# A change to a kernel

A Trainium2 kernel in raw Bass. Each change is traced through the code before it is run; then its result is given, and at the end why.

## The inputs

From the reference program:

~~~python
kernel_name = 'mk_xattn_seq_d1_seqx_r2_015b94'
~~~

The reference program's inputs, by name, type and shape:

~~~text
x: float32 [2, 2048, 640]
ctx_2048: float32 [2, 77, 1024]
L0_xattn_Wq: float32 [640, 640]
L0_xattn_Wk: float32 [640, 1024]
L0_xattn_Wv: float32 [640, 1024]
L0_xattn_Wk_ip: float32 [640, 1024]
L0_xattn_Wv_ip: float32 [640, 1024]
L0_xattn_Wo: float32 [640, 640]
L0_xattn_bo: float32 [640]
~~~

## The kernel

This version passes the check below. Parts that the changes do not touch are left out, as marked.

~~~python
import numpy as np
from contextlib import ExitStack
import concourse.bass as bass
from concourse import mybir
F32 = mybir.dt.float32
F32R = mybir.dt.float32r
F16 = mybir.dt.float16
ALU = mybir.AluOpType
ACT = mybir.ActivationFunctionType
AX_X = mybir.AxisListType.X
HEADS = 20
P = 128
TB = 512
def xattn_kernel(nc, x, ctx, wq, wk, wv, wo, bo, out):
    NB, _, G, _ = x.shape
    C = G * P
    HG = HEADS // G
    D = C // HEADS
    CC = ctx.shape[1]
    BL = ctx.shape[2]
    B = 2
    L = BL // B
    BPB = NB // B
    NU = NB * G
    TT = TB // P
    SCALE = float(D) ** -0.5
    TINY = 1e-30
    WARM_UP = 8
    RS = 3
    ROW_STEP = P // D
    DOWN = 2.0 ** -15
    X_TOPS, WQ_TOP, WO_TOP, V_TOP, TOPS = slice(0, G), G, G + 1, G + 2, G + 3
    def exists(t):
        return not isinstance(t, int) or 0 <= t < NB
    def shift(t, g, n):
        return t + (g + n) // G, (g + n) % G
    def nth(t, g):
        return t * G + g
    def slot_uses(t, g):
        return t * len(range(g % RS, G, RS)) + g // RS + 1
    def slot_before(t, g):
        back = next(n for n in range(1, 2 * G) if (g - n) % G % RS == g % RS)
        return shift(t, g, -back)
    def out_tiles(t, g):
        if isinstance(t, int):
            if (t, g) == (NB - 1, G - 2):
                return [(NB - 2, G - 3), (NB - 2, G - 2)]
            if (t, g) == (NB - 1, G - 1):
                return [(NB - 2, G - 1)]
            if t >= NB or (t, g) < (1, 1):
                return []
        return [(t - 1, g - 1) if g >= 1 else (t - 2, G - 1)]
    def filling(t, g):
        return isinstance(t, int) and t * G + g <= G
    def value_group(t, g):
        return (nth(t, g) + 1,) if isinstance(t, int) and -1 <= nth(t, g) < G - 1 else ()
    def query_group(t, g):
        return (nth(t, g) + 2,) if isinstance(t, int) and 0 <= nth(t, g) < G - 2 else ()
    def wo_chunks(t, g):
        return {0: (0, 1), G - 1: ()}.get(g, (g + 1,)) if isinstance(t, int) and t == 0 else ()
    def term_rows(term):
        return slice(1 + term, P, ROW_STEP)
    def is_last(t):
        return isinstance(t, int) and t == NB - 1
    def has_next(t):
        return not isinstance(t, int) or 0 <= t < NB - 1
    def x_split_at(t, g):
        return t + 1 if g == 2 and has_next(t) else None
    def wo_split_at(t, g):
        return {(0, 3): (0,), (0, 4): (1,), (1, 1): (2, 3), (1, 3): (4,)}.get((t, g), ()) if isinstance(t, int) else ()
    def x_in_half(t):
        return not isinstance(t, int) or t >= 2
    def o_in_half(t):
        return not isinstance(t, int) or t >= 1
    def from_step(first, t, g):
        return tuple(k for k in range(G) if isinstance(t, int) and nth(t, g) == first + k)
    def wq_again_at(t, g):
        return from_step(4, t, g)
    def wo_again_at(t, g):
        return from_step(7, t, g)
    def x_tops_at(t, g):
        if g == G - 1:
            return t + 2, (0, 1)
        return (t + 1, (2, 3, 4)) if g == 0 else (t + 1, ())
    def wq_top_at(t, g):
        return from_step(5, t, g)
    def wo_top_at(t, g):
        return from_step(7, t, g)
    def is_v_top(t, g):
        return isinstance(t, int) and (t, g) == (0, G - 1)
    def has_sums(t, g):
        if isinstance(t, int) and t < 3:
            return G <= nth(t, g) <= 2 * G + 2
        return g == 1 and has_next(t)
    def tops_before(t, g):
        if not isinstance(t, int) or t >= 3:
            return tops_before(2, G - 1) + G * (t - 2)
        total = 0
        for n in range(G - 1, nth(t, g)):
            at = n // G, n % G
            xt, chunks = x_tops_at(*at)
            total += (len(chunks) if xt >= 2 else 0) + len(wq_top_at(*at)) + len(wo_top_at(*at)) + is_v_top(*at)
        return total
    def sums_so_far(t, g):
        return nth(t, g) - G + 1 if isinstance(t, int) and t < 3 else G + 3 + t - 2
    def x_scaled_at(t, g):
        return t + 1 if g == 1 and has_next(t) and x_in_half(t + 1) else None
    def wq_half_high_at(t, g):
        return from_step(6, t, g)
    def wo_half_high_at(t, g):
        return {8: (0,), 9: (1,), 11: (2,), 12: (3,), 13: (4,)}.get(nth(t, g), ()) if isinstance(t, int) else ()
    def wq_half_low_at(t, g):
        return {6: (0,), 8: (1, 2), 9: (3,), 11: (4,)}.get(nth(t, g), ()) if isinstance(t, int) else ()
    def wo_half_low_at(t, g):
        return {9: (0, 1), 11: (2,), 13: (3, 4)}.get(nth(t, g), ()) if isinstance(t, int) else ()
    def attn_split_at(t, g):
        if isinstance(t, int) and (t, g) == (NB - 1, G - 1):
            return NB - 1, (0, 1, 2)
        if isinstance(t, int) and t == NB:
            return NB - 1, (3, 4) if g == 0 else ()
        return (t - 1, range(G)) if g == 0 and exists(t - 1) else (t, ())
    def run(engine, step, first, end):
        for g in (G - 2, G - 1):
            step(-1, g)
        for t in range(first):
            for g in range(G):
                step(t, g)
        with engine.Fori(first, end) as t:
            for g in range(G):
                step(t, g)
        for t in range(end, NB):
            for g in range(G):
                step(t, g)
        step(NB, 0)
    LOOP = (3, NB - 2)
    LOOP_PE = (BPB + 1, NB - 1)
    FIRST_DVE, FIRST_POOL = (0, 2), (1, 3, 4)
    SECOND_DVE = 4
    ON_DVE = len(FIRST_DVE) + 1
    LAST_DVE, LAST_POOL = (0,), (1, 2, 3, 4)
    with ExitStack() as stack:
        def sb(name, shape, dt, into=stack):
            return into.enter_context(nc.sbuf_tensor(name, shape, dt))
        def sem(name):
            return stack.enter_context(nc.semaphore(name))
        def sems(name, n):
            return [sem(f"{name}{i}") for i in range(n)]
        with ExitStack() as first_tiles:
            wq_hi = sb("wq_hi", [P, G, C], F32R, first_tiles)
        wq_16 = sb("wq_16", [P, G, 2, C], F16)
        with ExitStack() as start_up:
            wq_sb = sb("wq_sb", [P, G, C], F32, start_up)
        wq_lo = sb("wq_lo", [P, G, C], F32R)
        with ExitStack() as first_tile:
            wo_hi = sb("wo_hi", [P, G, C], F32R, first_tile)
        wo_16 = sb("wo_16", [P, G, 2, C], F16)
        with ExitStack() as start_up:
            wo_sb = sb("wo_sb", [P, G, C], F32, start_up)
        wo_lo = sb("wo_lo", [P, G, C], F32R)
        k_packed = sb("k_packed", [P, HG, G, BL], F32R)
        head_mask = sb("head_mask", [P, HG], F32)
        k_diag = sb("k_diag", [P, G, B, HG * L], F32R)
        v_hi = sb("v_hi", [L, B, C], F16)
        v_lo = sb("v_lo", [L, B, C], F16)
        v_scale = sb("v_scale", [P, G], F32)
        v_inv = sb("v_inv", [P, G], F32)
        bias = sb("bias", [P, G], F32)
        ident = sb("ident", [P, P], F32)
        ones = sb("ones", [L, D], F16)
        down = sb("down", [P, P], F32R)
        tops = sb("tops", [P, TOPS], F32R)
        sums = sb("sums", [P, TOPS], F32)
        x_sum, x_up = sb("x_sum", [P, 1], F32), sb("x_up", [P, 1], F32)
        wq_sum, wq_up = sb("wq_sum", [P, G], F32), sb("wq_up", [P, G], F32)
        wo_up, out_scale = sb("wo_up", [P, G], F32), sb("out_scale", [P, G], F32)
        v_sum, v_up, v_rel = sb("v_sum", [P, 1], F32), sb("v_up", [P, 1], F32), sb("v_rel", [P, G], F32)
        q_scale = sb("q_scale", [P, G], F32)
        x_f = sb("x_f", [P, G, TB], F32)
        with ExitStack() as first_tiles:
            x_hi = sb("x_hi", [P, G, TB], F32R, first_tiles)
        x_16 = sb("x_16", [P, G, 2, TB], F16)
        x_lo = sb("x_lo", [P, G, TB], F32R)
        q_hi = sb("q_hi", [P, RS, TB], F32R)
        q_lo = sb("q_lo", [P, RS, TB], F32R)
        q_packed = sb("q_packed", [P, RS, HG, TB], F32R)
        mx = sb("mx", [P, RS, HG, TT], F32)
        mxT = sb("mxT", [HG * TT, RS, P], F32R)
        with ExitStack() as start_up:
            wk_sb = sb("wk_sb", [P, CC, C], F32, start_up)
            k_hi = sb("k_hi", [P, G, BL], F32R, start_up)
            k_lo = sb("k_lo", [P, G, BL], F32R, start_up)
        p_f = sb("p_f", [L, HG, TB], F32)
        p_hi = sb("p_hi", [L, HG, TB], F16)
        p_lo = sb("p_lo", [L, HG, TB], F16)
        rden_t = sb("rden_t", [P, TB // D], F32)
        rden = sb("rden", [P, TB], F32)
        attn = sb("attn", [P, G, TB], F32)
        with ExitStack() as start_up:
            wv_sb = sb("wv_sb", [P, G, CC * P], F32, start_up)
            ctx_sb = sb("ctx_sb", [P, CC, BL], F32, start_up)
            vT = sb("vT", [P, BL], F32, start_up)
        with ExitStack() as first_tile:
            attn_hi = sb("attn_hi", [P, G, TB], F32R, first_tile)
        attn_16 = sb("attn_16", [P, G, 2, TB], F16)
        attn_lo = sb("attn_lo", [P, G, TB], F32R)
        x_res = sb("x_res", [P, RS, TB], F32)
        def bank(name):
            return stack.enter_context(nc.psum_tensor(name, [P, 512], F32))
        ps_q, ps_o, ps_pv, ps_den = bank("ps_q"), bank("ps_o"), bank("ps_pv"), bank("ps_den")
        ps_s = [bank("ps_s0"), bank("ps_s1")]
        ps_m = [bank("ps_m0"), bank("ps_m1")]
        ps_mT = ps_m[0][0:HG * TT, 512 - P:512]
        ps_k = [ps_s[0], ps_s[1], ps_pv, ps_den, ps_o]
        ps_v, ps_vt = ps_o[:, 0:BL], ps_o[0:L, 512 - B * P:512]
        ps_sum = ps_o[:, 0:TOPS]
        ps_last = [ps_q, ps_m[0], ps_m[1], ps_o, ps_s[0]]
        def out_bank(t, k):
            if is_last(t):
                return ps_last[k]
            return ps_q if isinstance(t, int) and (t, k) == (NB - 2, G - 2) else ps_o
        bias_in, ctx_in = sem("bias_in"), sems("ctx_in", CC // 2)
        wq_in, wo_in, x_in = sems("wq_in", G), sems("wo_in", G), sems("x_in", G)
        wk_in, wv_in = sems("wk_in", CC), sems("wv_in", G)
        kpack_in, q_cleared = sem("kpack_in"), sem("q_cleared")
        wq_hi_done, wq_lo_done = sem("wq_hi_done"), sem("wq_lo_done")
        wo_hi_done, wo_lo_done = sem("wo_hi_done"), sem("wo_lo_done")
        warm_ready = sem("warm_ready")
        zero_done, ident_done, mask_done, const_done = sem("zero_done"), sem("ident_done"), sem("mask_done"), sem("const_done")
        kproj_done, khi_done, klo_done, diag_done = sem("kproj_done"), sem("khi_done"), sem("klo_done"), sem("diag_done")
        vproj_done, vscale_done, vT_done = sem("vproj_done"), sem("vscale_done"), sem("vT_done")
        vtr_done, vhi_done, vlo_done = sem("vtr_done"), sem("vhi_done"), sem("vlo_done")
        xhi_done, xlo_dve, xlo_pool = sem("xhi_done"), sem("xlo_dve"), sem("xlo_pool")
        q_chunks, qhi_done, qlo_done = sem("q_chunks"), sem("qhi_done"), sem("qlo_done")
        pack_in = sems("pack_in", RS)
        PACK = 16 * (3 + 1)
        ms_done, max_done, mT_done, mT_copied = sem("ms_done"), sem("max_done"), sem("mT_done"), sem("mT_copied")
        s_done, pf_done, phi_done = sem("s_done"), sem("pf_done"), sem("phi_done")
        plo_done = sem("plo_done")
        pv_done, den_done, inv_done = sem("pv_done"), sem("den_done"), sem("inv_done")
        rden_done, norm_done = sem("rden_done"), sem("norm_done")
        ahi_done, alo_dve, alo_pool = sem("ahi_done"), sem("alo_dve"), sem("alo_pool")
        o_chunks, outs_done = sem("o_chunks"), sem("outs_done")
        res_in, out_in = sems("res_in", RS), sems("out_in", RS)
        last_done, last_in = sem("last_done"), sem("last_in")
        down_done, tops_done, sums_done, sums_read = sem("down_done"), sem("tops_done"), sem("sums_done"), sem("sums_read")
        x_up_step, w_scales, v_scales = sem("x_up_step"), sem("w_scales"), sem("v_scales")
        x_up_done, wq_up_done, wo_up_done = sem("x_up_done"), sem("wq_up_done"), sem("wo_up_done")
        qs_done, x_scaled = sem("qs_done"), sem("x_scaled")
        wq_scaled, wq_hi16, wq_lo16 = sem("wq_scaled"), sem("wq_hi16"), sem("wq_lo16")
        wo_scaled, wo_hi16, wo_lo16 = sem("wo_scaled"), sem("wo_hi16"), sem("wo_lo16")
        res_done, last_biased = sem("res_done"), sem("last_biased")
        block = stack.enter_context(nc.Block())
        @block.sync
        def _(sp):
            def load_x(t, chunks):
                for c in chunks:
                    if not isinstance(t, int) or t >= 1:
                        sp.wait_ge(q_chunks, G * nth(t - 1, 0) + c + 1)
                    src = NB - 1 if isinstance(t, int) and t == NB else t
                    sp.dma_start(x_f[:, c, :], x[src, :, c, :]).then_inc(x_in[c], 16)
            def load_w_again(w_sb, w, w_in, chunks_done, t, groups):
                for k in groups:
                    sp.wait_ge(chunks_done, G * (nth(t, k) + 1))
                    sp.dma_start(w_sb[:, k, :], w[:, k, :]).then_inc(w_in[k], 16)
            for c in range(CC):
                if c % 2 == 0:
                    sp.dma_start(ctx_sb[:, c:c + 2, :], ctx[:, c:c + 2, :]).then_inc(ctx_in[c // 2], 16)
                sp.dma_start(wk_sb[:, c, :], wk[:, c, :]).then_inc(wk_in[c], 16)
            def load_w(g):
                sp.dma_start(wq_sb[:, g, :], wq[:, g, :]).then_inc(wq_in[g], 16)
                if g == 0:
                    load_x(0, range(G))
                    sp.dma_start(bias[:, :], bo).then_inc(bias_in, 16)
                sp.dma_start(wv_sb[:, g, :], wv[:, g, :]).then_inc(wv_in[g], 16)
# ... lines 275 to 284 left out
            def load_max(t, g):
                sp.wait_ge(mT_copied, nth(t, g) + 1)
                sp.dma_start(q_packed[0:1, g % RS, :, :].bitcast(F32).rearrange("o i (a c) -> o (i a) c", c=P),
                             mxT[:, g % RS, :].bitcast(F32)).then_inc(pack_in[g % RS], 16)
            def pack_q(t, g):
                for terms, src, done in (((2, 0), q_hi, qhi_done), ((1,), q_lo, qlo_done)):
                    sp.wait_ge(done, nth(t, g) + 1)
                    for term in terms:
                        sp.dma_start(q_packed[term_rows(term), g % RS, :, :].bitcast(F32),
                                     src[:, g % RS, :].bitcast(F32)).then_inc(pack_in[g % RS], 16)
            def step(t, g):
# ... lines 296 to 301 left out
                if isinstance(t, int) and nth(t, g) in (-1, 0, 1):
                    load_x(1, {G - 1: (0, 1), 0: (2, 3), 1: (4,)}[g])
                if g == G - 2 and (not isinstance(t, int) or 0 <= t < NB - 1):
                    load_x(t + 2, range(G))
                for c in wo_chunks(t, g):
# ... lines 307 to 311 left out
        def _(pool):
# ... lines 313 to 324 left out
            def x_low(t, chunks):
                for c in chunks:
                    pool.wait_ge(xhi_done, G * t + c + 1)
                    if x_in_half(t):
                        nc.gpsimd.tensor_tensor(x_16[:, c, 1, :], x_f[:, c, :], x_16[:, c, 0, :],
                                                ALU.subtract).then_inc(xlo_pool, 1)
                        continue
                    nc.gpsimd.tensor_tensor(x_lo[:, c, :], x_f[:, c, :], x_hi[:, c, :].bitcast(F32),
                                            ALU.subtract).then_inc(xlo_pool, 1)
            def p_low(t, g, i):
                pool.wait_ge(phi_done, HG * nth(t, g) + i + 1)
                pool.wait_ge(pf_done, HG * nth(t, g) + i + 1)
                if exists(shift(t, g, -1)[0]):
                    pool.wait_ge(pv_done, nth(t, g))
                nc.gpsimd.tensor_tensor(p_lo[:, i, :], p_f[:, i, :], p_hi[:, i, :],
                                        ALU.subtract).then_inc(plo_done, 1)
            def attn_low(t, chunks):
                for c in chunks:
                    pool.wait_ge(ahi_done, G * t + c + 1)
                    if o_in_half(t):
                        nc.gpsimd.tensor_tensor(attn_16[:, c, 1, :], attn[:, c, :], attn_16[:, c, 0, :],
                                                ALU.subtract).then_inc(alo_pool, 1)
                        continue
                    nc.gpsimd.tensor_tensor(attn_lo[:, c, :], attn[:, c, :], attn_hi[:, c, :].bitcast(F32),
                                            ALU.subtract).then_inc(alo_pool, 1)
            x_low(0, FIRST_POOL)
            def wq_low(c):
                pool.wait_ge(wq_hi_done, c + 1)
                pool.wait_ge(wq_lo_done, c)
                nc.gpsimd.tensor_tensor(wq_lo[:, c, :], wq_sb[:, c, :], wq_hi[:, c, :].bitcast(F32),
                                        ALU.subtract).then_inc(wq_lo_done, 1)
            wq_low(1)
            def wo_low(c):
                pool.wait_ge(wo_hi_done, c + 1)
                nc.gpsimd.tensor_tensor(wo_lo[:, c, :], wo_sb[:, c, :], wo_hi[:, c, :].bitcast(F32),
                                        ALU.subtract).then_inc(wo_lo_done, 1)
            def w_half_low(groups, w_sb, w_16, hi, lo):
                for k in groups:
                    pool.wait_ge(hi, k + 1)
                    nc.gpsimd.tensor_tensor(w_16[:, k, 1, :], w_sb[:, k, :], w_16[:, k, 0, :],
                                            ALU.subtract).then_inc(lo, 1)
            def step(t, g):
                xt, (at, chunks) = x_split_at(t, g), attn_split_at(t, g)
                mine = [c for c in (LAST_POOL if is_last(at) else range(G)) if c in chunks]
                for c in query_group(t, g):
                    wq_low(c)
                if exists(t):
                    for i in range(HG):
                        p_low(t, g, i)
                attn_low(at, mine)
                if xt is not None:
                    x_low(xt, [c for c in range(G) if c != SECOND_DVE or not isinstance(xt, int) or xt != 1])
                for c in wo_split_at(t, g):
                    wo_low(c)
                w_half_low(wq_half_low_at(t, g), wq_sb, wq_16, wq_hi16, wq_lo16)
                w_half_low(wo_half_low_at(t, g), wo_sb, wo_16, wo_hi16, wo_lo16)
            run(pool, step, *LOOP)
        @block.scalar
        def _(act):
            def x_high(t, chunks):
                for c in chunks:
                    if exists(t - 1):
                        act.wait_ge(q_chunks, G * nth(t - 1, G - 1) + c + 1)
                    if x_in_half(t):
                        act.wait_ge(x_scaled, G * (t - 2) + c + 1)
                        nc.scalar.copy(x_16[:, c, 0, :], x_f[:, c, :]).then_inc(xhi_done, 1)
                        continue
                    act.wait_ge(x_in[c], 16 * (t + 1))
                    nc.scalar.copy(x_hi[:, c, :], x_f[:, c, :]).then_inc(xhi_done, 1)
            def x_scale(t):
                for c in range(G):
                    act.wait_ge(x_up_done, t - 1)
                    nc.scalar.mul(x_f[:, c, :], x_f[:, c, :], x_up[:, :]).then_inc(x_scaled, 1)
            def w_half_high(groups, w_sb, w_16, up, up_done, scaled, hi):
                for k in groups:
                    act.wait_ge(up_done, k + 1)
                    nc.scalar.mul(w_sb[:, k, :], w_sb[:, k, :], up[:, k:k + 1]).then_inc(scaled, 1)
                    act.wait_ge(scaled, k + 1)
                    nc.scalar.copy(w_16[:, k, 0, :], w_sb[:, k, :]).then_inc(hi, 1)
            def add_bias(t, k):
                act.wait_ge(res_in[k % RS], 16 * slot_uses(t, k))
                nc.scalar.add(x_res[:, k % RS, :], x_res[:, k % RS, :], bias[:, k:k + 1]).then_inc(res_done, 1)
            def add_last_bias(k):
                act.wait_ge(x_in[k], 16 * (NB + 1))
                nc.scalar.add(x_f[:, k, :], x_f[:, k, :], bias[:, k:k + 1]).then_inc(last_biased, 1)
            def start_k():
                for g in range(G):
                    act.wait_ge(kproj_done, g + 1)
                    nc.scalar.copy(k_hi[:, g, :], ps_k[g][:, 0:BL]).then_inc(khi_done, 1)
            def diagonal_k(b, heads):
                act.wait_ge(mask_done, 1)
                act.wait_ge(khi_done, G)
                for i in heads:
                    nc.scalar.mul(k_diag[:, :, b, L * i:L * (i + 1)],
                                  k_hi[:, :, L * b:L * (b + 1)].bitcast(F32),
                                  head_mask[:, i:i + 1]).then_inc(diag_done, 1)
            def w_high(w_in, w_sb, w_hi, done, chunks):
                for c in chunks:
                    act.wait_ge(w_in[c], 16)
                    nc.scalar.copy(w_hi[:, c, :], w_sb[:, c, :]).then_inc(done, 1)
            def v_high(g):
                act.wait_ge(vtr_done, B * (g + 1))
                nc.scalar.copy(v_hi[:, :, P * g:P * (g + 1)],
                               ps_vt.rearrange("l (b c) -> l b c", b=B)).then_inc(vhi_done, 1)
            def q_high(t, g):
                act.wait_ge(q_chunks, G * (nth(t, g) + 1))
                if exists(slot_before(t, g)[0]):
                    act.wait_ge(s_done, HG * (nth(*slot_before(t, g)) + 1))
                if x_in_half(t):
                    act.wait_ge(qs_done, nth(t - 2, g) + 1)
                    nc.scalar.mul(q_hi[:, g % RS, :], ps_q[:, :], q_scale[:, g:g + 1]).then_inc(qhi_done, 1)
                else:
                    nc.scalar.copy(q_hi[:, g % RS, :], ps_q[:, :]).then_inc(qhi_done, 1)
            def attn_high(t, chunks):
                for c in chunks:
                    act.wait_ge(norm_done, G * t + c + 1)
                    if exists(t - 1):
                        act.wait_ge(o_chunks, G * nth(t - 1, G - 1) + c + 1)
                    attn_high = attn_16[:, c, 0, :] if o_in_half(t) else attn_hi[:, c, :]
                    nc.scalar.copy(attn_high, attn[:, c, :]).then_inc(ahi_done, 1)
            def exponentials(t, g, i):
                act.wait_ge(s_done, HG * nth(t, g) + i + 1)
                if exists(shift(t, g, -1)[0]):
                    act.wait_ge(plo_done, HG * (nth(t, g) - 1) + i + 1)
                nc.scalar.activation(p_f[:, i, :], ps_s[i % 2][0:L, :], ACT.Exp,
                                     scale=SCALE).then_inc(pf_done, 1)
                if exists(shift(t, g, -1)[0]):
                    act.wait_ge(pv_done, nth(t, g))
                nc.scalar.activation(p_hi[:, i, :], ps_s[i % 2][0:L, :], ACT.Exp,
                                     scale=SCALE).then_inc(phi_done, 1)
            def copy_max(t, g):
                act.wait_ge(mT_done, nth(t, g) + 1)
                if exists(slot_before(t, g)[0]):
                    act.wait_ge(s_done, HG * (nth(*slot_before(t, g)) + 1))
                nc.scalar.copy(mxT[:, g % RS, :], ps_mT).then_inc(mT_copied, 1)
            def load_residual(t, k):
                if is_last(t):
                    return
                if exists(slot_before(t, k)[0]):
                    act.wait_ge(out_in[k % RS], 16 * slot_uses(*slot_before(t, k)))
                act.dma_start(x_res[:, k % RS, :], x[t, :, k, :]).then_inc(res_in[k % RS], 16)
            def store(t, k):
                act.wait_ge(outs_done, nth(t, k) + 1)
                if is_last(t):
                    act.dma_start(out[t, k], x_f[:, k, :]).then_inc(last_in, 16)
                    return
                act.dma_start(out[t, k], x_res[:, k % RS, :]).then_inc(out_in[k % RS], 16)
# ... lines 472 to 477 left out
            def step(t, g):
                xt, (at, chunks) = x_split_at(t, g), attn_split_at(t, g)
                for tile in out_tiles(t, g):
                    if o_in_half(tile[0]):
# ... lines 482 to 487 left out
                for tile in out_tiles(*shift(t, g, -1)):
                    store(*tile)
                attn_high(at, [c for c in (0, 1) if c in chunks])
                if exists(t):
                    exponentials(t, g, 2)
                for v in value_group(t, g) if exists(t) else ():
                    v_high(v)
                if exists(shift(t, g, 1)[0]):
                    copy_max(*shift(t, g, 1))
                for v in value_group(t, g) if not exists(t) else ():
                    v_high(v)
                if exists(t):
                    exponentials(t, g, 3)
                attn_high(at, [c for c in (2, 3) if c in chunks])
                for tile in out_tiles(*shift(t, g, 1)):
                    load_residual(*tile)
                attn_high(at, [c for c in (4,) if c in chunks])
                w_half_high(wq_half_high_at(t, g), wq_sb, wq_16, wq_up, wq_up_done, wq_scaled, wq_hi16)
                w_half_high(wo_half_high_at(t, g), wo_sb, wo_16, wo_up, wo_up_done, wo_scaled, wo_hi16)
                if x_scaled_at(t, g) is not None:
                    x_scale(x_scaled_at(t, g))
                if xt is not None:
                    x_high(xt, range(0, 4))
                if exists(shift(t, g, 2)[0]):
                    q_high(*shift(t, g, 2))
                if xt is not None:
                    x_high(xt, (4,))
                w_high(wq_in, wq_sb, wq_hi, wq_hi_done, query_group(*shift(t, g, 1)))
                if isinstance(t, int) and t == 0 and g <= 1:
# ... lines 517 to 521 left out
            for i in range(RS):
                act.wait_ge(out_in[i], 16 * (NB - 1) * len(range(i, G, RS)))
            act.wait_ge(last_in, 16 * G)
        @block.vector
        def _(dve):
            def start_k():
                for g in range(G):
                    dve.wait_ge(khi_done, g + 1)
                    nc.vector.tensor_tensor(k_lo[:, g, :], ps_k[g][:, 0:BL], k_hi[:, g, :].bitcast(F32),
                                            ALU.subtract).then_inc(klo_done, 1)
            def wq_low(chunks):
                for c in chunks:
                    dve.wait_ge(wq_hi_done, c + 1)
                    nc.vector.tensor_tensor(wq_lo[:, c, :], wq_sb[:, c, :],
                                            wq_hi[:, c, :].bitcast(F32), ALU.subtract).then_inc(wq_lo_done, 1)
            def scale_v(g):
                dve.wait_ge(vproj_done, g + 1)
                nc.vector.tensor_reduce(v_scale[:, g:g + 1], ps_v, AX_X, ALU.max,
                                        apply_absolute_value=True).then_inc(vscale_done, 1)
                dve.wait_ge(vscale_done, 3 * g + 1)
                nc.vector.tensor_scalar(v_scale[:, g:g + 1], v_scale[:, g:g + 1], TINY, None,
                                        ALU.max).then_inc(vscale_done, 1)
                dve.wait_ge(vscale_done, 3 * g + 2)
                nc.vector.reciprocal(v_inv[:, g:g + 1], v_scale[:, g:g + 1]).then_inc(vscale_done, 1)
                dve.wait_ge(vscale_done, 3 * g + 3)
                nc.vector.tensor_scalar(vT[:, :], ps_v, v_inv[:, g:g + 1], None, ALU.mult).then_inc(vT_done, 1)
            def v_low(g):
                dve.wait_ge(vhi_done, g + 1)
                nc.vector.tensor_tensor(v_lo[:, :, P * g:P * (g + 1)], ps_vt.rearrange("l (b c) -> l b c", b=B),
                                        v_hi[:, :, P * g:P * (g + 1)], ALU.subtract).then_inc(vlo_done, 1)
            def x_low(t, chunks):
                for c in chunks:
                    dve.wait_ge(xhi_done, G * t + c + 1)
                    nc.vector.tensor_tensor(x_lo[:, c, :], x_f[:, c, :], x_hi[:, c, :].bitcast(F32),
                                            ALU.subtract).then_inc(xlo_dve, 1)
            def q_low(t, g):
                dve.wait_ge(qhi_done, nth(t, g) + 1)
                if x_in_half(t):
                    nc.vector.scalar_tensor_tensor(q_lo[:, g % RS, :], ps_q[:, :], q_scale[:, g:g + 1],
                                                   q_hi[:, g % RS, :].bitcast(F32),
                                                   ALU.mult, ALU.subtract).then_inc(qlo_done, 1)
                    return
                nc.vector.tensor_tensor(q_lo[:, g % RS, :], ps_q[:, :], q_hi[:, g % RS, :].bitcast(F32),
                                        ALU.subtract).then_inc(qlo_done, 1)
            def reduce_max(t, g, tt):
                dve.wait_ge(ms_done, TT * nth(t, g) + tt + 1)
                if exists(slot_before(t, g)[0]):
                    dve.wait_ge(mT_done, nth(*slot_before(t, g)) + 1)
                nc.vector.tensor_reduce(mx[:, g % RS, :, tt],
                                        ps_m[tt % 2][:, 0:HG * L].rearrange("p (h k) -> p h k", k=L),
                                        AX_X, ALU.max).then_inc(max_done, 1)
            def invert_den(t, g):
                dve.wait_ge(pv_done, nth(t, g) + 1)
                nc.vector.transpose(rden[:, :], ps_den[:, :]).then_inc(den_done, 1)
                dve.wait_ge(den_done, nth(t, g) + 1)
                nc.vector.reciprocal(rden_t[:, :], rden[:, 0:TB:D]).then_inc(inv_done, 1)
                dve.wait_ge(inv_done, nth(t, g) + 1)
                nc.vector.transpose(rden[:, :], rden_t[:, :].unsqueeze(2).to_broadcast([P, TB // D, D])
                                    ).then_inc(rden_done, 1)
            def normalise(t, g):
                dve.wait_ge(rden_done, nth(t, g) + 1)
                if exists(t - 1):
                    dve.wait_ge(alo_pool, G * (t - 1) + g + 1)
                scale = v_rel if o_in_half(t) else v_scale
                nc.vector.scalar_tensor_tensor(attn[:, g, :], ps_pv[:, :], scale[:, g:g + 1], rden[:, :],
                                               ALU.mult, ALU.mult).then_inc(norm_done, 1)
            def attn_low(t, c):
                dve.wait_ge(ahi_done, G * t + c + 1)
                nc.vector.tensor_tensor(attn_16[:, c, 1, :], attn[:, c, :], attn_16[:, c, 0, :],
                                        ALU.subtract).then_inc(alo_dve, 1)
# ... lines 592 to 609 left out
            def largest(col, src, **flags):
                nc.vector.tensor_reduce(tops[:, col:col + 1], src, AX_X, ALU.max, **flags).then_inc(tops_done, 1)
            def find_tops(t, g):
                if is_v_top(t, g):
                    dve.wait_ge(down_done, 2)
                    dve.wait_ge(vscale_done, 3 * G)
                    largest(V_TOP, v_scale[:, :])
                xt, chunks = x_tops_at(t, g)
                if exists(xt) and x_in_half(xt):
                    for c in chunks:
                        dve.wait_ge(x_in[c], 16 * (xt + 1))
                        largest(c, x_f[:, c, :], apply_absolute_value=True)
                for k in wq_top_at(t, g):
                    dve.wait_ge(wq_in[k], 32)
                    largest(WQ_TOP, wq_sb[:, k, :], apply_absolute_value=True)
                for k in wo_top_at(t, g):
                    dve.wait_ge(wo_in[k], 32)
                    largest(WO_TOP, wo_sb[:, k, :], apply_absolute_value=True)
            def read_sums(t, g):
                dve.wait_ge(sums_done, sums_so_far(t, g))
                nc.vector.tensor_scalar(sums[:, :], ps_sum, TINY, None, ALU.max).then_inc(sums_read, 1)
            def set_scales(t, g):
                dve.wait_ge(sums_read, sums_so_far(t, g))
                if is_v_top(*shift(t, g, -1)):
                    nc.vector.tensor_copy(v_sum[:, :], sums[:, V_TOP:V_TOP + 1]).then_inc(v_scales, 1)
                    nc.vector.reciprocal(v_up[:, :], sums[:, V_TOP:V_TOP + 1]).then_inc(v_scales, 1)
                    dve.wait_ge(v_scales, 2)
                    nc.vector.tensor_scalar(v_rel[:, :], v_scale[:, :], v_up[:, :], None, ALU.mult).then_inc(v_scales, 1)
                    dve.wait_ge(v_scales, 3)
                if x_scaled_at(t, g) is not None:
                    if x_in_half(t):
                        dve.wait_ge(qs_done, nth(t - 2, G - 1) + 1)
                    nc.vector.tensor_reduce(x_sum[:, :], sums[:, X_TOPS], AX_X, ALU.max).then_inc(x_up_step, 1)
                    dve.wait_ge(x_up_step, t)
                    nc.vector.reciprocal(x_up[:, :], x_sum[:, :]).then_inc(x_up_done, 1)
                for k in wq_top_at(*shift(t, g, -1)):
                    nc.vector.tensor_copy(wq_sum[:, k:k + 1], sums[:, WQ_TOP:WQ_TOP + 1]).then_inc(w_scales, 1)
                    nc.vector.reciprocal(wq_up[:, k:k + 1], sums[:, WQ_TOP:WQ_TOP + 1]).then_inc(wq_up_done, 1)
                for k in wo_top_at(*shift(t, g, -1)):
                    nc.vector.tensor_scalar(out_scale[:, k:k + 1], sums[:, WO_TOP:WO_TOP + 1], v_sum[:, :], None,
                                            ALU.mult).then_inc(w_scales, 1)
                    nc.vector.reciprocal(wo_up[:, k:k + 1], sums[:, WO_TOP:WO_TOP + 1]).then_inc(wo_up_done, 1)
            def set_q_scale(t, g):
                if isinstance(t, int) and t == 2:
                    dve.wait_ge(wq_up_done, g + 1)
                    dve.wait_ge(w_scales, {0: 1, 1: 2, 2: 4, 3: 6, 4: 8}[g])
                nc.vector.tensor_scalar(q_scale[:, g:g + 1], wq_sum[:, g:g + 1], x_sum[:, :], None,
                                        ALU.mult).then_inc(qs_done, 1)
            nc.vector.memset(v_hi[:, 0, 0:TB], 1.0).then_inc(warm_ready, 1)
            dve.wait_ge(ident_done, 1)
            nc.vector.tensor_reduce(head_mask[:, :], ident[:, :].rearrange("p (d i) -> p i d", i=HG),
                                    AX_X, ALU.max).then_inc(mask_done, 1)
            wq_low((0,))
            x_low(0, FIRST_DVE)
            start_k()
            dve.wait_ge(bias_in, 16)
            def step(t, g):
                at, chunks = attn_split_at(t, g)
                last_t, last_g = shift(t, g, -1)
                if has_sums(t, g):
                    read_sums(t, g)
                if exists(shift(t, g, 1)[0]):
                    reduce_max(*shift(t, g, 1), 0)
                    reduce_max(*shift(t, g, 1), 1)
                for v in value_group(t, g) if exists(t) else ():
                    scale_v(v)
                if isinstance(t, int) and (t, g) == (0, 3):
                    x_low(1, (SECOND_DVE,))
                if exists(shift(t, g, 1)[0]):
                    reduce_max(*shift(t, g, 1), 2)
                    reduce_max(*shift(t, g, 1), 3)
                for v in value_group(t, g) if not exists(t) else ():
                    scale_v(v)
                for v in value_group(t, g):
                    v_low(v)
                if exists(shift(t, g, 3)[0]) and x_in_half(shift(t, g, 3)[0]):
                    set_q_scale(*shift(t, g, 3))
                if has_sums(t, g):
                    set_scales(t, g)
                if exists(last_t):
                    invert_den(last_t, last_g)
                    normalise(last_t, last_g)
                for c in LAST_DVE:
                    if is_last(at) and c in chunks:
                        attn_low(at, c)
                for tile in out_tiles(t, g):
                    finish_out(*tile)
                find_tops(t, g)
                if exists(shift(t, g, 2)[0]):
                    q_low(*shift(t, g, 2))
            run(dve, step, *LOOP)
            for k in range(G):
                finish_out(NB - 1, k)
        @block.tensor
        def _(pe):
            def warm_up():
                pe.wait_ge(warm_ready, 1)
                for _ in range(WARM_UP):
                    nc.tensor.matmul(ps_q[:, :], v_hi[:, 0, 0:P], v_hi[:, 0, 0:TB], start=True, stop=True)
            def start_k():
                for c in range(CC):
                    pe.wait_ge(ctx_in[c // 2], 16)
                    pe.wait_ge(wk_in[c], 16)
                    for g in range(G):
                        last = nc.tensor.matmul(ps_k[g][:, 0:BL], wk_sb[:, c, P * g:P * (g + 1)], ctx_sb[:, c, :],
                                                start=(c == 0), stop=(c == CC - 1))
                        if c == CC - 1:
                            last.then_inc(kproj_done, 1)
            def project_v(g, chunks):
                if g == 0:
                    pe.wait_ge(klo_done, G)
                else:
                    pe.wait_ge(vlo_done, g)
                pe.wait_ge(wv_in[g], 16)
                for c in chunks:
                    last = nc.tensor.matmul(ps_v, wv_sb[:, g, P * c:P * (c + 1)], ctx_sb[:, c, :],
                                            start=(c == 0), stop=(c == CC - 1))
                if CC - 1 in chunks:
                    last.then_inc(vproj_done, 1)
            def transpose_v(g):
                pe.wait_ge(ident_done, 1)
                pe.wait_ge(vT_done, g + 1)
                for b in range(B):
                    nc.tensor.transpose(ps_vt[:, P * b:P * (b + 1)], vT[:, L * b:L * (b + 1)],
                                        ident[:, :]).then_inc(vtr_done, 1)
            def halves(w_16, a_16):
                return w_16[:, :, 0, :], w_16[:, :, 1, :], a_16[:, :, 0, :], a_16[:, :, 1, :]
            def sum_tops(t, g):
                pe.wait_ge(tops_done, tops_before(t, g))
                if isinstance(t, int) and nth(t, g) == G:
                    pe.wait_ge(down_done, 2)
                    pe.wait_ge(vlo_done, G)
                tiles = out_tiles(t, g)
                if tiles and exists(shift(*tiles[0], -1)[0]):
                    pe.wait_ge(outs_done, nth(*tiles[0]))
                nc.tensor.matmul(ps_sum, down[:, :], tops[:, :], start=True, stop=True).then_inc(sums_done, 1)
            def project(ps, w_hi, w_lo, a_hi, a_lo, k, chunks, ready, done):
                for c in chunks:
                    ready(c)
                    for n, (w, a) in enumerate(((w_hi, a_hi), (w_lo, a_hi), (w_hi, a_lo))):
                        last = nc.tensor.matmul(ps[:, :], w[:, k, P * c:P * (c + 1)], a[:, c, :],
                                                start=(c == 0 and n == 0), stop=(c == G - 1 and n == 2))
                    last.then_inc(done, 1)
            def wait_x(t, c):
                pe.wait_ge(xhi_done, G * t + c + 1)
                if isinstance(t, int) and t == 0 and c in FIRST_DVE:
                    pe.wait_ge(xlo_dve, FIRST_DVE.index(c) + 1)
                elif isinstance(t, int) and t == 0:
                    pe.wait_ge(xlo_pool, FIRST_POOL.index(c) + 1)
                elif isinstance(t, int) and (t, c) == (1, SECOND_DVE):
                    pe.wait_ge(xlo_dve, ON_DVE)
                elif isinstance(t, int) and t == 1:
                    pe.wait_ge(xlo_pool, len(FIRST_POOL) + c + 1)
                else:
                    pe.wait_ge(xlo_pool, G * t + c + 1 - ON_DVE)
            def wait_attn(t, c):
                pe.wait_ge(ahi_done, G * t + c + 1)
                if is_last(t) and c in LAST_DVE:
                    pe.wait_ge(alo_dve, LAST_DVE.index(c) + 1)
                elif is_last(t):
                    pe.wait_ge(alo_pool, G * t + LAST_POOL.index(c) + 1)
                else:
                    pe.wait_ge(alo_pool, G * t + c + 1)
            def project_q(t, g, chunks):
                def ready(c):
                    if isinstance(t, int) and t == 0 and c == 0:
                        pe.wait_ge(wq_hi_done, g + 1)
                        pe.wait_ge(wq_lo_done, g + 1)
                    if isinstance(t, int) and t == 2 and c == 0:
                        pe.wait_ge(wq_lo16, g + 1)
                    if g == 0:
                        wait_x(t, c)
                if 0 in chunks and exists(shift(t, g, -1)[0]):
                    pe.wait_ge(qlo_done, nth(t, g))
                operands = halves(wq_16, x_16) if x_in_half(t) else (wq_hi, wq_lo, x_hi, x_lo)
                project(ps_q, *operands, g, chunks, ready, q_chunks)
            def max_scores(t, g, tt, b):
                if tt == 0:
                    pe.wait_ge(qhi_done, nth(t, g) + 1)
                if tt >= 2:
                    pe.wait_ge(max_done, TT * nth(t, g) + tt - 1)
                elif exists(shift(t, g, -1)[0]):
                    pe.wait_ge(max_done, TT * (nth(t, g) - 1) + tt + 3)
                    pe.wait_ge(mT_copied, nth(t, g))
                nc.tensor.matmul(ps_m[tt % 2][:, 0:HG * L], q_hi[:, g % RS, P * tt:P * (tt + 1)],
                                 k_diag[:, g, b, :], start=True, stop=True).then_inc(ms_done, 1)
            def transpose_max(t, g):
                pe.wait_ge(max_done, TT * (nth(t, g) + 1))
                nc.tensor.transpose(ps_mT, mx[:, g % RS, :, :].rearrange("p i t -> p (i t)"),
                                    ident[:, :]).then_inc(mT_done, 1)
            def scores(t, g, i, b):
                if i == 0:
                    pe.wait_ge(pack_in[g % RS], PACK * slot_uses(t, g))
                if i >= 2 or exists(shift(t, g, -1)[0]):
                    pe.wait_ge(phi_done, HG * nth(t, g) + i - 1)
                nc.tensor.matmul(ps_s[i % 2][0:L, :], k_packed[:, i, g, L * b:L * (b + 1)],
                                 q_packed[:, g % RS, i, :], start=True, stop=True).then_inc(s_done, 1)
            def values(t, g, b):
                def attend(v, p, **flags):
                    for i in range(HG):
                        nc.tensor.matmul(ps_pv[D * i:D * (i + 1), :], v[:, b, P * g + D * i:P * g + D * (i + 1)],
                                         p[:, i, :], tile_position=(0, D * i), **flags)
                def add_up(p, **flags):
                    for i in range(HG):
                        last = nc.tensor.matmul(ps_den[D * i:D * (i + 1), :], ones[:, :], p[:, i, :],
                                                tile_position=(0, D * i), **flags)
                    return last
                pe.wait_ge(phi_done, HG * (nth(t, g) + 1))
                if exists(shift(t, g, -1)[0]):
                    pe.wait_ge(norm_done, nth(t, g))
                attend(v_hi, p_hi, start=True, stop=False)
                attend(v_lo, p_hi, start=False, stop=False)
                add_up(p_hi, start=True, stop=False)
                pe.wait_ge(plo_done, HG * (nth(t, g) + 1))
                attend(v_hi, p_lo, start=False, stop=True)
                add_up(p_lo, start=False, stop=True).then_inc(pv_done, 1)
            def project_out(t, k, chunks):
                def ready(c):
                    if isinstance(t, int) and t == 0 and c == 0:
                        pe.wait_ge(wo_hi_done, k + 1)
                        pe.wait_ge(wo_lo_done, k + 1)
                    if isinstance(t, int) and t == 1 and c == 0:
                        pe.wait_ge(wo_lo16, k + 1)
                    if k == 0:
                        wait_attn(t, c)
                if chunks[0] == 0 and out_bank(t, k) is ps_q:
                    pe.wait_ge(qlo_done, NU)
                elif chunks[0] == 0 and exists(shift(t, k, -1)[0]):
                    pe.wait_ge(outs_done, nth(t, k))
                operands = halves(wo_16, attn_16) if o_in_half(t) else (wo_hi, wo_lo, attn_hi, attn_lo)
                project(out_bank(t, k), *operands, k, chunks, ready, o_chunks)
            def last_tiles(c):
                w_hi, w_lo, a_hi, a_lo = halves(wo_16, attn_16)
                wait_attn(NB - 1, c)
                for k in range(G):
                    if c == 0 and k == 0:
                        pe.wait_ge(outs_done, nth(NB - 2, G - 1))
                    if c == 0 and k == 1:
                        pe.wait_ge(max_done, TT * NU)
                        pe.wait_ge(mT_copied, NU)
                    if c == 0 and k == 3:
                        pe.wait_ge(outs_done, nth(NB - 1, 0))
                    if c == 0 and k == 4:
                        pe.wait_ge(phi_done, HG * NU)
                    for n, (w, a) in enumerate(((w_hi, a_hi), (w_lo, a_hi), (w_hi, a_lo))):
                        last = nc.tensor.matmul(ps_last[k][:, :], w[:, k, P * c:P * (c + 1)], a[:, c, :],
                                                start=(c == 0 and n == 0), stop=(c == G - 1 and n == 2))
                    if c == G - 1:
                        last.then_inc(last_done, 1)
            warm_up()
            start_k()
            def batch(t):
                return t // BPB if isinstance(t, int) else B - 1
            def fill(t, g):
                max_t, max_g = shift(t, g, 1)
                last_t, last_g = shift(t, g, -1)
                query = shift(t, g, 2)
                if (t, g) == (-1, G - 2):
                    project_q(*query, range(G))
                    return
                if (t, g) == (-1, G - 1):
                    project_v(0, range(0, CC // 2))
                    pe.wait_ge(diag_done, HG)
                    max_scores(max_t, max_g, 0, batch(max_t))
                    max_scores(max_t, max_g, 1, batch(max_t))
                    project_v(0, range(CC // 2, CC))
                    max_scores(max_t, max_g, 2, batch(max_t))
                    max_scores(max_t, max_g, 3, batch(max_t))
                    project_q(*query, (0,))
                    transpose_max(max_t, max_g)
                    project_q(*query, (1,))
                    transpose_v(0)
                    project_q(*query, range(2, G))
                    return
                for v in value_group(t, g):
                    project_v(v, range(CC))
                if value_group(t, g):
                    max_scores(max_t, max_g, 0, batch(max_t))
                    max_scores(max_t, max_g, 1, batch(max_t))
                if (t, g) == (0, 0):
                    pe.wait_ge(kpack_in, 16 * 3)
                    pe.wait_ge(const_done, 2)
                if exists(t):
                    scores(t, g, 0, batch(t))
                    scores(t, g, 1, batch(t))
                if exists(last_t):
                    pe.wait_ge(vlo_done, nth(t, g))
                    values(last_t, last_g, batch(last_t))
                if has_sums(t, g):
                    sum_tops(t, g)
                if not value_group(t, g):
                    max_scores(max_t, max_g, 0, batch(max_t))
                    max_scores(max_t, max_g, 1, batch(max_t))
                project_q(*query, (0,))
                max_scores(max_t, max_g, 2, batch(max_t))
                max_scores(max_t, max_g, 3, batch(max_t))
                scores(t, g, 2, batch(t))
                for v in value_group(t, g):
                    transpose_v(v)
                if not exists(last_t):
                    project_q(*query, (1,))
                scores(t, g, 3, batch(t))
                if exists(last_t):
                    project_q(*query, (1,))
                transpose_max(max_t, max_g)
                project_q(*query, range(2, G))
            def step(t, g):
                max_t, max_g = shift(t, g, 1)
                last_t, last_g = shift(t, g, -1)
                tiles = out_tiles(t, g)
                if filling(t, g):
                    fill(t, g)
                    return
                if isinstance(t, int) and (t, g) == (1, 1):
                    pe.wait_ge(diag_done, HG * B)
                values(last_t, last_g, batch(last_t))
                if exists(t):
                    scores(t, g, 0, batch(t))
                    scores(t, g, 1, batch(t))
                if has_sums(t, g):
                    sum_tops(t, g)
                if exists(max_t):
                    max_scores(max_t, max_g, 0, batch(max_t))
                    max_scores(max_t, max_g, 1, batch(max_t))
                if has_sums(t, g):
                    pe.wait_ge(sums_read, sums_so_far(t, g))
                if tiles:
                    project_out(*tiles[0], (0, 1))
                if exists(max_t):
                    max_scores(max_t, max_g, 2, batch(max_t))
# ... lines 940 to 960 left out
def kernel(x, ctx_2048, L0_xattn_Wq, L0_xattn_Wk, L0_xattn_Wv, L0_xattn_Wk_ip, L0_xattn_Wv_ip, L0_xattn_Wo,
# ... lines 962 to 965 left out
    _, L, CC = ctx_2048.shape
    G = C // P
    NB = Bn * S // TB
    def w_layout(w):
        w = np.asarray(w)
        return np.ascontiguousarray(w.reshape(w.shape[0], -1, P).transpose(2, 1, 0))
    def heads_inside(w):
        w = np.asarray(w)
        return w.reshape(G, P * HEADS // C, C // HEADS, -1).transpose(0, 2, 1, 3).reshape(w.shape)
    def by_group(w):
        w = w_layout(w)
        return np.ascontiguousarray(w.reshape(P, -1, G, P).transpose(0, 2, 1, 3).reshape(P, G, -1))
# ... lines 978 to 985 left out
    }
    nc = bacc.Bacc("TRN2", target_bir_lowering=False, num_devices=1)
    aps = [nc.dram_tensor(f"in_{n}", a.shape, mybir.dt.from_np(a.dtype), kind="ExternalInput").ap()
           for n, a in arrays.items()]
    out = nc.dram_tensor("out", (NB, G, P, TB), F32, kind="ExternalOutput").ap()
# ... lines 991 to 995 left out
~~~

## The check

Each version is built for the chip and then run in the instruction-level simulator with its race detector on. The run must end, and the outputs must be finite and agree with the reference within bounds. A version can fail by a data race, a semaphore race, a deadlock, NaN or inf, wrong values, a read of memory that it has not written, or a refusal by the build. The simulator fills memory that was never written with NaN and refuses most reads of bytes that still belong to an earlier tile.

## Change 1, to the kernel above

~~~diff
--- before.py
+++ after.py
@@ -69,13 +69,13 @@
     def wo_split_at(t, g):
         return {(0, 3): (0,), (0, 4): (1,), (1, 1): (2, 3), (1, 3): (4,)}.get((t, g), ()) if isinstance(t, int) else ()
     def x_in_half(t):
-        return not isinstance(t, int) or t >= 2
+        return False
     def o_in_half(t):
         return not isinstance(t, int) or t >= 1
     def from_step(first, t, g):
         return tuple(k for k in range(G) if isinstance(t, int) and nth(t, g) == first + k)
     def wq_again_at(t, g):
-        return from_step(4, t, g)
+        return ()
     def wo_again_at(t, g):
         return from_step(7, t, g)
     def x_tops_at(t, g):
@@ -83,7 +83,7 @@
             return t + 2, (0, 1)
         return (t + 1, (2, 3, 4)) if g == 0 else (t + 1, ())
     def wq_top_at(t, g):
-        return from_step(5, t, g)
+        return ()
     def wo_top_at(t, g):
         return from_step(7, t, g)
     def is_v_top(t, g):
@@ -91,7 +91,7 @@
     def has_sums(t, g):
         if isinstance(t, int) and t < 3:
             return G <= nth(t, g) <= 2 * G + 2
-        return g == 1 and has_next(t)
+        return False
     def tops_before(t, g):
         if not isinstance(t, int) or t >= 3:
             return tops_before(2, G - 1) + G * (t - 2)
@@ -99,18 +99,18 @@
         for n in range(G - 1, nth(t, g)):
             at = n // G, n % G
             xt, chunks = x_tops_at(*at)
-            total += (len(chunks) if xt >= 2 else 0) + len(wq_top_at(*at)) + len(wo_top_at(*at)) + is_v_top(*at)
+            total += (len(chunks) if x_in_half(xt) else 0) + len(wq_top_at(*at)) + len(wo_top_at(*at)) + is_v_top(*at)
         return total
     def sums_so_far(t, g):
         return nth(t, g) - G + 1 if isinstance(t, int) and t < 3 else G + 3 + t - 2
     def x_scaled_at(t, g):
         return t + 1 if g == 1 and has_next(t) and x_in_half(t + 1) else None
     def wq_half_high_at(t, g):
-        return from_step(6, t, g)
+        return ()
     def wo_half_high_at(t, g):
         return {8: (0,), 9: (1,), 11: (2,), 12: (3,), 13: (4,)}.get(nth(t, g), ()) if isinstance(t, int) else ()
     def wq_half_low_at(t, g):
-        return {6: (0,), 8: (1, 2), 9: (3,), 11: (4,)}.get(nth(t, g), ()) if isinstance(t, int) else ()
+        return ()
     def wo_half_low_at(t, g):
         return {9: (0, 1), 11: (2,), 13: (3, 4)}.get(nth(t, g), ()) if isinstance(t, int) else ()
     def attn_split_at(t, g):
@@ -775,8 +775,6 @@
                     if isinstance(t, int) and t == 0 and c == 0:
                         pe.wait_ge(wq_hi_done, g + 1)
                         pe.wait_ge(wq_lo_done, g + 1)
-                    if isinstance(t, int) and t == 2 and c == 0:
-                        pe.wait_ge(wq_lo16, g + 1)
                     if g == 0:
                         wait_x(t, c)
                 if 0 in chunks and exists(shift(t, g, -1)[0]):
~~~

### Trace

1. The diff in order.
 - `x_in_half` returns False: moves tiles t >= 2 from `x_16` to `x_hi`/`x_lo`, and turns off `x_scale`, `set_q_scale` and the x tops.
 - `wq_again_at`, `wq_top_at`, `wq_half_high_at`, `wq_half_low_at` return (): `wq_sb`, `wq_16`, `tops` column 5, `wq_sum`, `wq_up`, semaphores `wq_in`, `w_scales`, `wq_up_done`, `wq_scaled`, `wq_hi16`, `wq_lo16`.
 - `has_sums` is False for t >= 3 and for the loop variable: `ps_sum` in bank `ps_o`, `sums_done`, `sums_read`.
 - `tops_before` counts x tops through `x_in_half`: `tops_done`.
 - `project_q` loses `pe.wait_ge(wq_lo16, g + 1)`.

2. Weights, with G = 5. `wq_hi` and `wq_16` share bytes, because `first_tiles` closes before `wq_16` is made: `wq_hi` takes 4C bytes per group and `wq_16` takes 2*2*C, the same. `wq_sb` and `wq_lo` share bytes likewise. Does anything overwrite `wq_hi` or `wq_lo` after tile 0? The writers were `load_w_again` through `wq_again_at`, the `mul` in `w_half_high`, the fp16 copy and `w_half_low`. All four now run over empty groups. `wq_low(c)` writes the last bytes, and tile 0 waits `wq_hi_done` and `wq_lo_done` at `g + 1`, so both stay valid for every later tile. The removed `wq_lo16` wait protected only `wq_16`, which no instruction reads now.

3. x operands. `x_hi` holds 5*512*4 = 10240 bytes per partition and `x_16` 5*2*512*2 = 10240, on the same bytes; `x_16` is never written or read now. `x_lo` has its own allocation.
 - Write of `x_hi[:, c]` for tile t: `act.wait_ge(q_chunks, G * nth(t - 1, G - 1) + c + 1)`, then `act.wait_ge(x_in[c], 16 * (t + 1))`. For t = 2, c = 0 the values are 5*9+1 = 46 and 48. Count 46 comes from group 4 of tile 1, the last reader of `x_hi[:, 0]` and `x_lo[:, 0]`.
 - Write of `x_lo[:, c]`: the pool waits `xhi_done` at `G * t + c + 1`, which stands behind that same `q_chunks` count. The overwrite is ordered.
 - In the loop both values are linear in t, and the branch is a Python False, so no loop variable is tested as a Boolean.

4. `x_f` reuse. `load_x(t)` waits `q_chunks` at `G * nth(t - 1, 0) + c + 1`. That projection waited `xhi_done` and the low count in `wait_x`, so both readers of `x_f[:, c]` are finished. For t = 2 the pool has made 3 + 4 increments before; chunk 0 needs 10+1-3 = 8, the eighth. A middle tile, t = 5, chunk 4: 25+5-3 = 27 = 7 + 3*5 + 5. The extra load t = NB waits on tile NB - 1 group 0, and `add_last_bias` reads it after 16*(NB + 1). That count is still reached, as load calls are unchanged.

5. Query path. `q_high` takes the `copy` branch and `q_low` the `tensor_tensor` branch. Are the values right without `q_scale`? `x_f` is no longer multiplied by `x_up`, `wq_sb` no longer by `wq_up`, so `ps_q` holds the unscaled product. The slot wait `s_done` on `slot_before` stands before the branch, and `qlo_done` still frees `ps_q`. The ACT and DVE readers of `ps_q` stay serial through `qhi_done`. The operands have the types and shapes of tiles 0 and 1, so legality closes.

6. `tops_done`. DVE now increments at step 4 (`V_TOP`) and steps 7 to 11 (`WO_TOP`), six in all. `tops_before` gives 1 for steps 5, 6 and 7, then 2 at step 8 and 6 at step 12. Each is met by an earlier DVE step. The loop formula is not called, since `has_sums` is False there.

7. `sum_tops` reads all 8 columns of `tops`, while columns 0 to 5 never get a top. Are they uninitialised? In the passing version the sum of step 5 runs after only columns 0, 1 and `V_TOP` are written, with column 5 and `WO_TOP` still without a top, and the matmul reads them all. So an initial fill must exist; `down_done` at 2 gates both the first top and the first sum. Its line is left out, but a finite constant there reaches only `sums` columns that nothing uses now.

8. Bank `ps_o` between sums. Step 5 goes through `fill`, which has no `sums_read` wait. Step 6 formerly waited for tops made after `read_sums` of step 5; now it needs only count 1, already met. Can the matmul of step 6 overwrite `ps_sum` while DVE reads it? PE first runs `values(1, 0)`, which waits `norm_done` at 5. DVE makes that fifth increment in step 5, after `read_sums` and after `set_scales` waited `sums_read` at 1. The matmul is therefore ordered behind the read.

9. Steps 7 to 12. PE waits `sums_read` at `sums_so_far` before `project_out` in steps 6 to 12, values 2 to 8, so each next sum follows its predecessor's read. DVE overwrites `WO_TOP` at the end of a step whose `read_sums` waited for that step's sum. Step 13 and the loop have no sum, and `project_out` keeps its `outs_done` wait.

10. `set_scales`. V scales run at step 5; `wo` scales at 8 to 12, all inside `has_sums`. `wo_up_done` still reaches 5, so `wo_half_high` at 8, 9, 11, 12, 13 is served. `w_scales` now ends at 5 instead of 10. Which printed line waits on it? Only `set_q_scale`, with 1, 2, 4, 6, 8, and its caller's test `x_in_half(...)` is False, so it never runs. `finish_out`, which must use `out_scale`, is left out; whether it waits on `w_scales` cannot be read here.

11. Other removed waits. `x_up_done`, `qs_done`, `x_scaled` and `wq_lo16` have no live waiter in the printed code. The DVE waits `wq_in[k]` at 32 go with `wq_top_at`, so the missing second load starves nobody.

12. The riskiest new access is the step 6 sum into `ps_o`, closed by `pe.wait_ge(norm_done, nth(t, g))` in `values`. Reuse of `x_hi` is closed by the `q_chunks` wait. Precision stays that of the two-part product of tiles 0 and 1. The one open point is a possible `w_scales` count in `finish_out`, where a value above 5 would hang; no printed line shows one. The forecast is a pass, with that reservation.

Verdict before the run: it passes the check (chance of passing: 72 in 100).

### Result

The version passed the check.

## Why change 1 passed

A near version deadlocked:

~~~text
DeadlockException: Deadlock detected!
simulate(): machine quiescent with 7 timeline(s) still parked — deadlock:
  The program has branches, so an instruction said to be still to come may never run.
  Core 0: PE is stuck at I-4365 (EventSemaphore, just before kernel.py:750): wq_lo16 (Sem203) is 0 and must be >= 1. Nothing found on this core adds to it.
  Core 0: PL is stuck at I-645 (EventSemaphore, just before kernel.py:339): phi_done (Sem169) is 36 and must be >= 37. ACT I-1515 (Activation, kernel.py:453) would add 1, but comes 4 instructions after I-1509, where ACT is stuck; 83 more instructions would add to it.
[cut]
~~~

From that version to this one:

~~~diff
--- before.py
+++ after.py
@@ -776,6 +776,4 @@
                         pe.wait_ge(wq_hi_done, g + 1)
                         pe.wait_ge(wq_lo_done, g + 1)
-                    if isinstance(t, int) and t == 2 and c == 0:
-                        pe.wait_ge(wq_lo16, g + 1)
                     if g == 0:
                         wait_x(t, c)
~~~

With `x_in_half` returning False, every query projection takes `(wq_hi, wq_lo, x_hi, x_lo)`, so `wq_16` has no reader. The edit also empties `wq_half_low_at`, whose call to `w_half_low` is the printed source of increments on `wq_lo16`.

A wait on `wq_lo16` could therefore never be met. The near version kept `pe.wait_ge(wq_lo16, g + 1)` for `t == 2 and c == 0`. Its message shows PE stuck with `wq_lo16` at 0 where 1 is needed, and adds "Nothing found on this core adds to it". Pool, waiting for `phi_done` 37, is behind: 36 is 4 heads times 9 steps. Between the two versions only the two lines of that wait differ, and without them the run passed. The rule, from the code and the message, is that a wait needs a live increment.

Dropping the wait costs no ordering. Tile 0 still waits `wq_hi_done` and `wq_lo_done` at `g + 1`, and the printed later writers of those bytes run over empty groups.

The quieter risk is the sum of step 6 into `ps_o`, which now needs only one top. `pe.wait_ge(norm_done, nth(t, g))` in `values` needs 5. The fifth increment follows the DVE wait on `sums_read` at 1, so the earlier sum has been read.

On a chip. No chip run of this version is shown, and a pass in the simulator leaves that open.

The trace in hindsight. The forecast was right. Step 2 decided it: it found that the `wq_lo16` wait guarded only `wq_16`, now unread, and that the `wq_hi` and `wq_lo` bytes keep their last writers. Step 11 confirmed that no printed waiter of `wq_lo16` is left, and step 8 closed the `ps_o` sum. The counts recompute: 46, 48, 8 and 27 in steps 3 and 4; six tops; eight sums; five `w_scales` increments.

Steps 7 and 10 rested on left-out lines, the initial fill of `tops` and the waits of `finish_out`. The pass settles both for the simulator: neither an unwritten read nor a hang on `w_scales` occurred.

To carry over. When an edit turns off a path by emptying its step lists, find each semaphore that path incremented, and check that every live wait on it can still reach its count and that what each removed or lowered wait ordered is either unused now or ordered by another wait.
